# A change to a kernel

A Trainium2 kernel in raw Bass. Each change is traced through the code before it is run; then its result is given, and at the end why.

## The inputs

The reference program's inputs, by name, type and shape:

~~~text
L0_attn_x: float32 [2, 2048, 256]
L0_attn_Wq: float32 [256, 256]
L0_attn_Wk: float32 [256, 256]
L0_attn_Wv: float32 [256, 256]
L0_attn_Wo: float32 [256, 256]
L0_attn_ln_g: float32 [256]
L0_attn_ln_b: float32 [256]
L0_attn_head_scales: float32 [8]
L0_attn_head_dirs: float32 [8, 3]
L0_ffn_wqkv: float32 [2, 256, 1536]
L0_ffn_q_scale: float32 [2, 64]
L0_ffn_k_scale: float32 [2, 64]
L0_ffn_wo: float32 [2, 512, 256]
L0_ffn_ln_g: float32 [2, 256]
L0_ffn_ln_b: float32 [2, 256]
L0_ffn_w1: float32 [2, 256, 1364]
L0_ffn_b1: float32 [2, 1364]
L0_ffn_w2: float32 [2, 682, 256]
L0_ffn_b2: float32 [2, 256]
L0_c: float32 [2, 256]
L0_wmod: float32 [256, 1536]
~~~

## The kernel

This version passes the check below. Parts that the changes do not touch are left out, as marked.

~~~python
import math
from contextlib import ExitStack
import numpy as np
import concourse.bass as bass
from concourse import mybir
from concourse.bass import ds
F32 = mybir.dt.float32
F32R = mybir.dt.float32r
BF16 = mybir.dt.bfloat16
ALU = mybir.AluOpType
ACT = mybir.ActivationFunctionType
AX = mybir.AxisListType
P = 128
B, T, C = 2, 2048, 256
NT = T // P
TILES = B * NT
CC = C // P
GT = 4
GTOK = GT * P
GROUPS = TILES // GT
GPB = GROUPS // B
H, D = 8, 32
BH = B * H
EPS = 1e-5
NEG = -1e30
DEPTH, LD, HID = 2, 64, 682
# ... lines 27 to 31 left out
PER_LAYER = 2 * CC + 2
WQKV_PIECE, WO_PIECE = CC + 1, 2 * CC + 1
START = 1
XS = NT + 1
class Counter:
    def __init__(self, eng, sem, per=0, turn=0, base=START):
        self.eng, self.sem, self.per, self.turn, self.base, self.n = eng, sem, per, turn, base, 0
    def link(self, ins):
        self.n += 1
        ins.then_inc(self.sem, 1)
        self.eng.wait_ge(self.sem, self.turn * self.per + (self.base + self.n))
    def closed(self):
        assert self.n == self.per, (self.n, self.per)
class Shared:
    def __init__(self, nc, ctx):
        self.sems = ctx
        sb, _, _ = allocators(nc, ctx, ctx)
        self.ident, self.ident_bf = sb("ident", [P, P]), sb("ident_bf", [P, P], BF16)
        self.half = sb("half", [P, 2 * H])
        self.mod = sb("mod", [P, B, 6, C])
        self.scales = sb("scales", [P, H])
        self.x3 = sb("x3", [P, B * XS, C])
        self.h1 = self.x3[:, 0:TILES, :]
# ... lines 55 to 62 left out
        self.x1 = nc.dram_tensor("x1", [B * T, C], F32).ap()
        self.pieces = nc.dram_tensor("weight_parts", [2, BH - 1, P, PIECE], F32).ap()
def allocators(nc, ctx, sems, prefix=""):
    def sb(name, shape, dt=F32):
        return ctx.enter_context(nc.sbuf_tensor(prefix + name, shape, dt))
    def ps(name, shape, dt=F32):
        return ctx.enter_context(nc.psum_tensor(prefix + name, shape, dt))
    def sem(name):
        return sems.enter_context(nc.semaphore(prefix + name))
    return sb, ps, sem
def prime(nc, sems, more=()):
    extra = dict(more)
    with nc.Block() as block:
        @block.sync
        def _(sp):
            for name, s in sems.items():
                sp.sem_inc(s, START + extra.get(name, 0))
def row_tiles(x):
    return x.rearrange("(t p) c -> p t c", p=P)
class FirstWeights:
    def __init__(self, nc, ctx, S):
        sb, _, sem = allocators(nc, ctx, S.sems)
# ... lines 85 to 90 left out
def setup_phase(nc, S, E, io):
    with ExitStack() as ctx:
        sb, ps, sem = allocators(nc, ctx, S.sems)
# ... lines 94 to 103 left out
        exp_done, wide_done, mod_done, chain = sem("exp_done"), sem("wide_done"), sem("mod_done"), sem("setup_chain")
# ... lines 105 to 161 left out
def ln_stats(dve, c, stats, mv, carrier, pieces):
    for t in range(GT):
        for k, piece in enumerate(pieces(t)):
            last = dve.bn_stats(stats[:, t, k, :], piece)
    c.link(last)
    dve.memset(carrier, 0.0)
    n = len(pieces(0))
    for t in range(GT):
        last = dve.bn_aggr(mv[:, t, :], stats[:, t, 0:n, :].rearrange("p k s -> p (k s)"))
    return last
def qkv_phase(nc, S, E, io):
    with ExitStack() as ctx:
        sb, ps, sem = allocators(nc, ctx, S.sems)
        w, cos, sin, ln_g, ln_b, dirs = E.w, E.cos, E.sin, E.ln_g, E.ln_b, E.dirs
        dirs_q = sb("dirs_q", [P, CC, H])
        xin = sb("xin", [P, GT, C])
        stats, mv = sb("stats", [P, GT, 1, 6]), sb("mv", [P, GT, 2])
        var, rstd = sb("var", [P, 2, GT]), sb("rstd", [P, 2, GT])
        xhat = sb("xhat", [P, GT, C])
        h_now = sb("h_now", [P, GT, C])
        carrier = sb("carrier", [P, 1])
# ... lines 183 to 192 left out
        x_in = sem("q_x_in")
# ... lines 194 to 197 left out
        with nc.Block() as block:
# ... lines 199 to 222 left out
            def _(act):
                def inputs(n):
                    for k in range(CC):
                        act.wait_ge(q["xt_ready"], CC * n + k + 1 + START)
                        act.wait_ge(q["v_ready"], 2 * n + START)
                        act.activation(xnt[:, k, :], tp[:, k, :], ACT.Identity, bias=ln_b[:, k:k + 1],
                                       scale=ln_g[:, k:k + 1]).then_inc(q["xnt_ready"], 1)
                    act.activation(S.h1[:, ds(n * GT, GT), :], h_now[:, :, :], ACT.Copy).then_inc(q["h_kept"], 1)
                def group(n, more):
                    for u in range(4):
                        act.wait_ge(q["rope_done"], 4 * n + u + 1 + START)
                        if u == 0:
                            act.wait_ge(q["parts_out"], 16 * 8 * n + START)
                        act.activation(hi[:, u // 2, u % 2, :], qk[:, u // 2, u % 2, :], ACT.Copy).then_inc(q["hi_done"], 1)
                        if u >= 2:
                            act.wait_ge(q["v_ready"], 2 * n + u - 1 + START)
                            act.activation(S.v[:, ds(n * GT + 2 * (u - 2), 2), :, :],
                                           v_ps[:, u - 2, :].rearrange("p (t h d) -> p t h d", t=2, h=H), ACT.Copy).then_inc(q["v_used"], 1)
                    for u in range(2):
                        if u and more:
                            inputs(n + 1)
                        act.wait_ge(q["dot_ready"], 2 * n + u + 1 + START)
                        if u == 0:
                            act.wait_ge(q["dots_out"], 16 * 2 * n + START)
                        act.activation(dots_sb[:, u, :], dot_ps[:, :], ACT.Copy).then_inc(q["dot_used"], 1)
# ... lines 248 to 253 left out
            def _(pe):
# ... lines 255 to 261 left out
                def group(n, more):
                    pe.wait_ge(q["xnt_ready"], CC * n + CC + START)
                    for u in range(4):
                        pe.wait_ge(q["qk_used"], 4 * n + u + 1 + START)
                        for rot in range(2):
                            c0 = (u // 2 * 2 + rot) * C + u % 2 * P
                            for k in range(CC):
                                last = pe.matmul(qk_ps[:, u % 2, rot, :], w[:, k, c0:c0 + P], xnt[:, k, :],
                                                 start=k == 0, stop=k == CC - 1)
                        last.then_inc(q["qk_ready"], 1)
                    for u in range(2):
                        if u == 0:
                            pe.wait_ge(q["v_used"], 2 * n + START)
                            pe.wait_ge(q["dot_used"], 2 * n + START)
                        for t in range(2):
                            for k in range(CC):
                                last = pe.matmul(v_ps[:, u, t * C:(t + 1) * C], xnt[:, k, (2 * u + t) * P:(2 * u + t + 1) * P],
                                                 w[:, k, 4 * C:5 * C], start=k == 0, stop=k == CC - 1)
                        last.then_inc(q["v_ready"], 1)
                    for u in range(2):
                        if u and more:
                            transposed(n + 1)
                        pe.wait_ge(q["v_used"], 2 * n + 1 + START)
                        pe.wait_ge(q["dot_used"], 2 * n + u + START)
                        pe.wait_ge(q["rope_done"], 4 * n + 2 * u + 2 + START)
                        for k in range(CC):
                            last = pe.matmul(dot_ps[:, :], (dirs_q if u == 0 else dirs)[:, k, :], qk[:, u, k, :],
                                             start=k == 0, stop=k == CC - 1)
                        last.then_inc(q["dot_ready"], 1)
# ... lines 291 to 296 left out
            def _(dve):
                LINKS = 5
                def mod(n, s):
                    return S.mod[:, ds(n // GPB, 1), s, :].to_broadcast([P, GT, C])
                def statistics(n):
                    c = Counter(dve, q["chain1"], LINKS, n)
                    dve.wait_ge(x_in, 16 * n + 16)
                    c.link(ln_stats(dve, c, stats, mv, carrier[:, :], lambda t: [xin[:, t, :]]))
                    dve.tensor_scalar(var[:, 0, :], mv[:, :, 1], EPS, None, ALU.add).then_inc(q["var1"], 1)
                def modulated(n):
# ... lines 307 to 310 left out
                    last.then_inc(q["x_used"], 1)
                    dve.wait_ge(q["x_used"], n + 1 + START)
                    c.link(dve.tensor_tensor(xhat[:, :, :], xhat[:, :, :], mod(n, 1), ALU.mult))
                def shifted(n):
                    c = Counter(dve, q["chain1"], LINKS, n, 3 + START)
                    dve.wait_ge(q["h_kept"], n + START)
                    dve.tensor_tensor(h_now[:, :, :], xhat[:, :, :], mod(n, 0), ALU.add).then_inc(q["h_ready"], 1)
                    dve.wait_ge(q["h_ready"], n + 1 + START)
                    c.link(ln_stats(dve, c, stats, mv, carrier[:, :], lambda t: [h_now[:, t, :]]))
                    dve.tensor_scalar(var[:, 1, :], mv[:, :, 1], EPS, None, ALU.add).then_inc(q["var2"], 1)
                def normed(n):
                    dve.wait_ge(q["rstd2"], n + 1 + START)
# ... lines 323 to 327 left out
                def rotate(n, u):
                    here = ds(n % GPB * GTOK, GTOK)
# ... lines 330 to 337 left out
                    dve.tensor_tensor(qk[:, u // 2, u % 2, :], rot_c[:, u % 2, :], rot_s[:, u % 2, :], ALU.add).then_inc(q["rope_done"], 1)
                def low_part(n, u):
                    dve.wait_ge(q["hi_done"], 4 * n + u + 1 + START)
                    dve.tensor_tensor(lo[:, u // 2, u % 2, :], qk[:, u // 2, u % 2, :], hi[:, u // 2, u % 2, :].bitcast(F32),
                                      ALU.subtract).then_inc(q["lo_done"], 1)
                def group(n, more):
                    if more:
                        statistics(n + 1)
                    for u, piece in enumerate((modulated, shifted, normed, None)):
                        rotate(n, u)
                        if u:
                            low_part(n, u - 1)
                        if more and piece:
                            piece(n + 1)
                    low_part(n, 3)
                dve.wait_ge(E.loaded, E.count)
                dve.tensor_scalar(dirs_q[:, :, :], dirs[:, :, :], math.sqrt(D), None, ALU.mult).then_inc(q["qk_used"], 2)
# ... lines 355 to 361 left out
def attention_phase(nc, S, io):
    NG = NT // GT
    A_TILES = [(it, c) for it in range(NT) for c in range(it // GT + 1)]
    NA = len(A_TILES)
    A_ALL = NA + 1
# ... lines 367 to 390 left out
    with ExitStack() as ctx:
        sb, ps, sem = allocators(nc, ctx, S.sems)
# ... lines 393 to 422 left out
        LOAD, SENT, OUT = 16 * 6, 16 * 3, 16 * NG
# ... lines 424 to 427 left out
        with nc.Block() as block:
            @block.sync
            def _(sp):
                def send(b, g, s):
                    evens = SENT * (NG // 2) * (b + 1) + START
                    sp.wait_ge(q["o_used"], b * NG + g + 1 + O0 + START)
                    for kind in range(2):
                        if kind and g == NG - 1:
                            sp.wait_ge(out_sent[0], evens)
                        sp.dma_start(raw[s][g * D:(g + 1) * D, kind, :], out_t[kind * HALF:kind * HALF + D, g % 2, :]).then_inc(out_sent[g % 2], 16)
                    sp.dma_start(S.sums[ds(b, 1), :, chunk(g)].rearrange("h k t -> (h k) t"),
                                 out_t[D:D + HALF + 1:HALF, g % 2, :]).then_inc(out_sent[g % 2], 16)
# ... lines 440 to 442 left out
                def geo_fetch(b, g):
                    sp.dma_start(geo[:, :, chunk(g)], S.geo[ds(b, 1), :, chunk(g)].to_broadcast([P, 2, GTOK])).then_inc(geo_in[g], 16)
                def sums_load(b):
                    flat = S.sums.rearrange("b k (p n) -> (b k p) n", p=HALF)
                    first, sent = b * P, SENT * (NG // 2) * (b + 1) + START
                    sp.wait_ge(out_sent[1], sent)
                    sp.dma_start(sums[:, :], flat[ds(first, P), :]).then_inc(q["sums_in"], 16)
                def shares_store(b):
                    flat = S.shares.rearrange("b k (p n) -> (b k p) n", p=HALF)
                    first = b * P
                    sp.wait_ge(q["shared"], b + 1 + START)
                    sp.dma_start(flat[ds(first, P), :], sums[:, :]).then_inc(q["shares_out"], 16)
                def shares_load(b):
                    flat = S.shares.rearrange("b k (p n) -> (b k p) n", p=HALF)
                    first = b * P
                    sp.wait_ge(q["shares_out"], 16 * (b + 1) + START)
                    for g in range(NG):
                        sp.dma_start(shares[g * D:(g + 1) * D, :, :], flat[ds(first, P), :].rearrange("(k g p) n -> g k (p n)", k=2, g=NG)[g:g + 1].to_broadcast([D, 2, GTOK])).then_inc(q["shares_in"], 16)
                def o_store(b):
                    first = [b // H * (NG * H) + b % H + g * H for g in range(NG)]
# ... lines 463 to 511 left out
                sp.wait_ge(q["chain"], CHAIN + START)
# ... lines 513 to 527 left out
            def _(pool):
# ... lines 529 to 538 left out
                def normalise(b, s):
                    for k in range(2):
                        pool.wait_ge(out_sent[k], SENT * (NG // 2) * (b + 1) + START)
                    pool.wait_ge(q["shares_in"], OUT * (b + 1) + START)
                    pool.tensor_tensor(raw[s][:, :, :], raw[s][:, :, :], shares[:, :, :], ALU.mult).then_inc(q["weighed"], 1)
                    pool.wait_ge(q["weighed"], b + 1 + START)
                    pool.wait_ge(q["o_out"], OUT * b + START)
                    pool.tensor_tensor(summed[:, :], raw[s][:, 0, :], raw[s][:, 1, :], ALU.add).then_inc(q["summed"], 1)
# ... lines 547 to 549 left out
                def turn(b, s, k, before, more):
# ... lines 551 to 555 left out
                    if before:
                        normalise(b - 1, (s - 1) % SETS)
# ... lines 558 to 562 left out
                normalise(BH - 1, (BH - 1) % SETS)
                pool.wait_ge(max_out, 16 * BH)
            @block.tensor
            def _(pe):
                def maxima(a, s, k, x):
                    count, first = a * A_ALL + x, isinstance(a, int) and a == 0
# ... lines 569 to 574 left out
                    if x >= 2 or not first:
# ... lines 576 to 580 left out
                    slot = a_ps[:, x % 2, :]
                    ins = pe.matmul(slot[:, 0:n], q3[s][0:ROWS, it * P:(it + 1) * P], k3[s][0:ROWS, c * GTOK:c * GTOK + n], start=True, stop=not diag)
                    if diag:
                        ins = pe.matmul(slot[:, n - P:n], S.ident_bf[:, :], mask_n[:, :], start=False, stop=True)
# ... lines 585 to 636 left out
            def _(act):
                def keep(b, g):
                    act.wait_ge(q["pv_done"], b * NB + last_of_group[g] + 1 + PV0 + START)
                    act.wait_ge(out_sent[g % 2], SENT * (b * (NG // 2) + g // 2) + START)
                    act.activation(out_t[0:HALF + VW, g % 2, :], o_ps[0:HALF + VW, g % 2, :], ACT.Copy).then_inc(q["o_used"], 1)
                def piece_high(k):
                    act.wait_ge(piece_in, 16 * k + 16)
                    act.activation(piece_hi[:, :], piece_lo[:, :].bitcast(F32), ACT.Copy).then_inc(q["piece_hi"], 1)
                def turn(b, before, more):
                    for s, (g, j) in enumerate(B_STEPS):
# ... lines 647 to 651 left out
                        if before and s == 2:
                            keep(b - 1, NG - 1)
                        for g0 in range(NG - 1):
                            if s == last_of_group[g0] + 3:
                                keep(b, g0)
# ... lines 657 to 659 left out
                act.activation(kp_t[:, :, :], turned_ps, ACT.Copy).then_inc(q["kp_kept"], 1)
                turn(0, False, True)
                with act.Fori(1, BH - 1) as b:
                    turn(b, True, True)
                turn(BH - 1, True, False)
                keep(BH - 1, NG - 1)
            @block.vector
            def _(dve):
                def maxima(a, s):
# ... lines 669 to 678 left out
                    if s == NA - 1:
                        dve.wait_ge(q["a_used"], count + 1 + START)
                        c = Counter(dve, q["max_chain"], 3, a)
                        c.link(dve.tensor_reduce(row_max[:, :], chunk_max[:, :, :], AX.X, ALU.max))
                        c.link(dve.tensor_scalar(max_parts[:, 0:NT], row_max[:, :], -1.0, None, ALU.mult))
                        c.link(dve.scalar_tensor_tensor(max_parts[:, NT:2 * NT], row_max[:, :], -1.0,
                                                        max_parts[:, 0:NT].bitcast(F32), ALU.mult, ALU.subtract))
                        c.closed()
                        dve.tensor_copy(row_max[:, 0:1], row_max[:, 0:1]).then_inc(q["parts_ready"], 1)
                def exponents(b, i):
# ... lines 689 to 694 left out
                    ins = dve.scalar_tensor_tensor(out[:, off:GTOK], geo[:, 1, at], kp_t[:, j, ds(b, 1)].rearrange("p o -> p o"),
                                                   geo[:, 0, at], ALU.add, ALU.mult)
                    if j >= GT * g:
# ... lines 698 to 700 left out
                        ins = dve.tensor_tensor(out[:, off:off + P], out[:, off:off + P], later[:, :], ALU.min)
                    ins.then_inc(q["geo_ready"], 1)
                def piece_low(k):
                    dve.wait_ge(q["piece_hi"], k + 1 + START)
                    dve.tensor_tensor(piece_lo[:, :], piece_lo[:, :].bitcast(F32), piece_hi[:, :].bitcast(F32), ALU.subtract).then_inc(q["piece_lo"], 1)
                def invert(b):
# ... lines 707 to 709 left out
                    dve.tensor_scalar(sums[:, :], sums[:, :], share[:, ds(b % H, 1)].rearrange("p o -> p o"), None, ALU.mult).then_inc(q["shared"], 1)
# ... lines 711 to 715 left out
                                    maxima(b + 1, x)
                        for i in (2 * p + 2, 2 * p + 3):
                            if i < NB:
                                exponents(b, i)
                            elif more:
                                exponents(b + 1, i - NB)
                        if before and p == 11:
                            invert(b - 1)
                        if more and p == 16:
                            piece_low(b)
                for s in range(SETS):
                    dve.memset(k3[s][MAXROW:ALLROWS, :].bitcast(F32), 1.0).then_inc(q["setup"], 1)
                    dve.memset(vx[s][:, :, D:VW], 1.0).then_inc(q["setup"], 1)
                dve.memset(chunk_max[:, :, :], -3.0e38).then_inc(q["cleared"], 1)
                dve.memset(o_ps[:, :, :], 0.0).then_inc(q["setup"], 1)
                dve.tensor_scalar(share[0:HALF, :], S.scales[0:HALF, :], -1.0, 1.0, ALU.mult, ALU.add)
                dve.tensor_copy(share[HALF:P, :], S.scales[HALF:P, :])
                dve.wait_ge(q["dots_in"], 16 + START)
                c = Counter(dve, q["chain"], CHAIN)
                qp, kp = dots[:, 0, :], dots[:, 1, :]
                c.link(dve.tensor_tensor_scan(top, kp, kp, -3.0e38, ALU.max, ALU.max))
                c.link(dve.tensor_tensor_scan(low, kp, kp, 3.0e38, ALU.min, ALU.min))
                c.link(dve.scalar_tensor_tensor(top, qp, 0.0, top, ALU.is_ge, ALU.mult))
                c.link(dve.scalar_tensor_tensor(low, qp, 0.0, low, ALU.is_lt, ALU.mult))
                c.link(dve.scalar_tensor_tensor(top, top, -1.0, low, ALU.mult, ALU.subtract))
                c.closed()
                dve.wait_ge(q["cleared"], 1 + START)
                dve.wait_ge(masks_in, 16 * 3)
                for x in range(A_ALL):
                    maxima(0, x)
                dve.wait_ge(q["kp_kept"], 1 + START)
                exponents(0, 0)
                exponents(0, 1)
# ... lines 749 to 754 stand in the diff
    S.local = {n: sem("l_" + n) for n in (
        "w wo tables folded setup ht_low ht_ready ht_done x_ready sq_done norm_done inv_done rot_done q_sum k_sum k_done "
        "q_tr k_tr q_t_done k_t_done v_done s_ready top_done max_link p_done den_link pn_done pt_ready "
        "pt_done pv_done o_done y_ready y_read norm_link").split()}
    S.masks_in = sem("masks_in")
    S.local_in = [sem(f"l_h_in{k}") for k in range(2)]
    S.ff = {n: sem("f_" + n) for n in (
        "w w1 h_in h_used var rstd chain hn_done tr_ready ht_done ag_ready gate_done act_done y_ready y_link y_done hi_done lo_done act_hi act_lo").split()}
class LayerWeights:
    def __init__(self, nc, ctx):
        sb, _, _ = allocators(nc, ctx, ctx)
        self.w = sb("w_local", [P, 2, CC, 3 * INNER], F32R)
        self.wo = sb("wo_local", [P, KIN, C])
        self.table, self.scale = sb("table", [P, 4, NT, LD]), sb("qk_scale", [P, 4, LD])
        self.w1 = sb("w1", [P, 2, CC, 2 * HID], F32R)
        self.b1, self.b2 = sb("b1", [P, 2, HC]), sb("b2", [P, 1, C])
        self.lg, self.lb = sb("lg", [P, CC]), sb("lb", [P, CC])
    def load_local(self, eng, S, io, layer):
        first, q = layer * PER_LAYER, S.local
        for part in range(2):
            eng.dma_start(self.w[:, part, :, :].bitcast(F32), S.pieces[part, ds(first + WQKV_PIECE, CC)].rearrange("k p n -> p k n")).then_inc(q["w"], 16)
        for k in range(4):
            eng.dma_start(self.table[:, k, :, :].rearrange("p t d -> p (t d)"), io["xpos"][k]).then_inc(q["tables"], 16)
            eng.dma_start(self.scale[:, k, :], io["qk_scale"][ds(layer, 1), k, :].to_broadcast([P, LD])).then_inc(q["tables"], 16)
        eng.dma_start(self.wo[:, :, :].rearrange("p k n -> p (k n)"), io["pieces"][ds(first + WO_PIECE, 1), :, 0:KIN * C].rearrange("o p n -> p (o n)")).then_inc(q["wo"], 16)
    def load_up(self, eng, S, io, layer):
        for part in range(2):
            eng.dma_start(self.w1[:, part, :, :].bitcast(F32), S.pieces[part, ds(layer * PER_LAYER + W1_PIECE, CC), :, 0:2 * HID].rearrange("k p n -> p k n")).then_inc(S.ff["w1"], 16)
        eng.dma_start(self.b1[:, :, :].rearrange("p a k -> p (a k)"), io["b1"][ds(layer, 1)].rearrange("l p n -> p (l n)")).then_inc(S.ff["w1"], 16)
        eng.dma_start(self.b2[:, 0, :], io["b2"][ds(layer, 1), :].to_broadcast([P, C])).then_inc(S.ff["w1"], 16)
        eng.dma_start(self.lg[:, :], io["lg"][ds(layer, 1)].rearrange("l p k -> p (l k)")).then_inc(S.ff["w1"], 16)
        eng.dma_start(self.lb[:, :], io["lb"][ds(layer, 1)].rearrange("l p k -> p (l k)")).then_inc(S.ff["w1"], 16)
# ... lines 787 to 890 stand in the diff
def load_shifted(eng, dst, stream, first_slot, n, signal):
    half = C // 2
    eng.dma_start(dst[:, :, 0:half], stream[:, ds(first_slot, n), 0:half]).then_inc(signal, 16)
    eng.dma_start(dst[1:P, :, half:C], stream[0:P - 1, ds(first_slot, n), half:C]).then_inc(signal, 16)
    eng.dma_start(dst[0:1, :, half:C], stream[P - 1:P, ds(first_slot - 1, n), half:C]).then_inc(signal, 16)
def local_attention_phase(nc, S, W, io, layer):
    with ExitStack() as ctx:
        sb, ps, sem = allocators(nc, ctx, S.sems)
        w, wo, table, scale = W.w, W.wo, W.table, W.scale
        mask_even = sb("mask_even", [P, NT // 2, 2 * P], BF16)
        mask_odd = sb("mask_odd", [P, 1, 2 * P], BF16)
        h = sb("h_in", [P, 2, 1, C])
        ht = sb("ht", [P, 2, CC, P], F32R)
        sq = sb("sq", [P, 2 * H, LD])
        norm2, inv = sb("norm2", [P, 2 * H]), sb("inv", [P, 2, 2 * H])
        rot_c, rot_s = sb("rot_c2", [P, 2, H, LD]), sb("rot_s2", [P, 2, H, LD])
        qk = sb("qk_nat", [P, 2, H, LD])
        q_t = sb("q_t", [P, 2, PAIRS, P])
        k_t = sb("k_t", [P, PAIRS, 2, P])
        v = sb("v_ring", [P, 2, INNER])
        top, bias = sb("top2", [P, H]), sb("bias2", [P, H])
        den, rden = sb("den", [P, H]), sb("rden", [P, H])
        probs = sb("probs2", [P, H, 2 * P])
        pt = sb("pt", [P, 2, 4, P])
        o_t = sb("o_t2", [P, PAIRS, P])
        in_ps = ps("in_ps", [P, 3, 512])
        pt_ps = ps("pt_ps", [P, 2, 512])
        s_ps = ps("s_ps", [P, 2, 512])
        o_ps = ps("o_ps2", [P, 512])
        q, h_in = S.local, S.local_in
        def at(t):
            return layer * TILES + t
        LAST = TILES - 1
        def tiles(eng, body):
            with eng.Fori(0, TILES // 2 - 1) as i:
                for p in range(2):
                    body(2 * i + p, p, 2)
            body(LAST - 1, 0, 1)
            body(LAST, 1, 0)
        with nc.Block() as block:
            @block.sync
            def _(sp):
                load_shifted(sp, h[:, 0, :, :], S.x2, slot(0), 1, h_in[0])
                load_shifted(sp, h[:, 1, :, :], S.x2, slot(1), 1, h_in[1])
                with sp.Fori(1, TILES // 2) as i:
                    for p in range(2):
                        sp.wait_ge(q["ht_ready"], at(2 * i + p) - 1 + START)
                        load_shifted(sp, h[:, p, :, :], S.x2, slot(2 * i + p), 1, h_in[p])
            PARTS = ((0, 0), (0, 1), (1, 0))
            @block.tensor
            def _(pe):
# ... lines 942 to 947 left out
                def make_product(u, j):
# ... lines 949 to 956 left out
                    for i, (k, (a, b)) in enumerate(steps):
# ... lines 958 to 965 left out
                def scores(t, p, x):
                    if x == 1:
                        pe.wait_ge(q["y_read"], at(t) + START)
                    pe.wait_ge(q["p_done"], 4 * at(t) + x - 1 + P0 + START)
                    mask = mask_odd[:, :, :] if p else mask_even[:, ds(t // 2 % (NT // 2), 1), :]
                    bank = s_ps[:, x % 2, :]
                    pe.matmul(bank.rearrange("p (a n) -> p a n", a=2), S.ident_bf[:, :], mask.to_broadcast([P, 2, 2 * P]), start=True, stop=False)
# ... lines 973 to 997 left out
                def project(t):
                    pe.wait_ge(q["p_done"], 4 * at(t) + 4 + P0 + START)
                    pe.wait_ge(q["o_done"], at(t) + 1 + START)
                    for x in range(KIN):
                        last = pe.matmul(s_ps[:, 1, 0:C], o_t[:, x, :], wo[:, x, :], start=x == 0, stop=x == KIN - 1)
                    last.then_inc(q["y_ready"], 1)
                def tile(t, p, more):
# ... lines 1005 to 1023 left out
                    project(t)
# ... lines 1025 to 1038 left out
            def _(act):
                def make_input(u):
                    act.wait_ge(q["ht_ready"], at(u) + 1 + START)
                    act.wait_ge(q["x_ready"], 3 * at(u) + START)
                    act.activation(ht[:, 0, :, :].rearrange("p k n -> p (k n)"), in_ps[:, 1, 0:CC * P], ACT.Copy).then_inc(q["ht_done"], 1)
# ... lines 1044 to 1048 left out
                def make_values(u, p):
                    act.wait_ge(q["x_ready"], 3 * at(u) + 3 + START)
                    act.wait_ge(q["pv_done"], 4 * at(u) + P0 + START)
                    act.activation(v[:, p, :], in_ps[:, 2, :], ACT.Copy).then_inc(q["v_done"], 1)
                def make_keys(u, p):
                    act.wait_ge(q["k_tr"], at(u) + 1 + START)
                    act.activation(k_t[:, :, p, :], pt_ps[:, 1, :].rearrange("p (x n) -> p x n", x=PAIRS), ACT.Copy).then_inc(q["k_t_done"], 1)
                def exponentials(t, p, x):
                    act.wait_ge(q["top_done"], 4 * at(t) + x + 1 + START)
                    for a in range(2):
                        hd = 2 * x + a
                        last = act.activation(probs[:, hd, :], s_ps[:, x % 2, a * 2 * P:(a + 1) * 2 * P], ACT.Exp,
                                              bias=bias[:, hd:hd + 1], scale=inv[:, p, hd:hd + 1], accum_out=den[:, hd:hd + 1])
                    last.then_inc(q["p_done"], 1)
                def copy_probs(t, x):
                    act.wait_ge(q["pt_ready"], 4 * at(t) + x + 1 + START)
                    act.wait_ge(q["pv_done"], 4 * at(t) + x - 1 + P0 + START)
                    act.activation(pt[:, x % 2, :, :].rearrange("p s n -> p (s n)"), pt_ps[:, x % 2, :], ACT.Copy).then_inc(q["pt_done"], 1)
                def tile(t, p, more):
# ... lines 1068 to 1077 left out
                    act.wait_ge(q["pv_done"], 4 * at(t) + 4 + P0 + START)
                    act.wait_ge(q["y_ready"], at(t) + START)
                    act.activation(o_t[:, :, :].rearrange("p x n -> p (x n)"), o_ps[:, :], ACT.Copy).then_inc(q["o_done"], 1)
# ... lines 1081 to 1094 left out
            def _(dve):
                def make_low_input(u):
                    dve.wait_ge(q["ht_done"], at(u) + 1 + START)
                    dve.tensor_tensor(ht[:, 1, :, :].rearrange("p k n -> p (k n)"), in_ps[:, 1, 0:CC * P],
                                      ht[:, 0, :, :].rearrange("p k n -> p (k n)").bitcast(F32), ALU.subtract).then_inc(q["ht_low"], 1)
                def make_rotated(u, g):
# ... lines 1101 to 1107 left out
                    half = LD // 2
                    dve.tensor_tensor(rot_c[:, g, :, :], x, table[:, 2 * g, row, :].to_broadcast([P, H, LD]), ALU.mult)
# ... lines 1110 to 1113 left out
                def make_norms(u):
                    dve.wait_ge(q["sq_done"], at(u) + 1 + START)
                    dve.wait_ge(q["inv_done"], at(u) + START)
                    dve.tensor_reduce(norm2[:, :], sq[:, :, :], AX.X, ALU.add).then_inc(q["norm_link"], 1)
                    dve.wait_ge(q["norm_link"], at(u) + 1 + START)
                    dve.tensor_scalar(norm2[:, :], norm2[:, :], 1e-24, None, ALU.max).then_inc(q["norm_done"], 1)
                def make_keys(u, p):
                    dve.wait_ge(q["k_sum"], at(u) + 1 + START)
                    dve.wait_ge(q["inv_done"], at(u) + 1 + START)
                    dve.tensor_tensor(qk[:, 1, :, :], qk[:, 1, :, :], inv[:, p, H:2 * H].unsqueeze(2).to_broadcast([P, H, LD]), ALU.mult).then_inc(q["k_done"], 1)
# ... lines 1124 to 1129 left out
                def maxima(t, p, x):
# ... lines 1131 to 1136 left out
                    dve.scalar_tensor_tensor(bias[:, hs], top[:, hs], -1.0, inv[:, p, hs], ALU.mult, ALU.mult).then_inc(q["top_done"], 1)
                def normalise(t, x):
                    dve.wait_ge(q["p_done"], 4 * at(t) + x + 1 + P0 + START)
                    dve.reciprocal(rden[:, 2 * x:2 * x + 2], den[:, 2 * x:2 * x + 2]).then_inc(q["den_link"], 1)
                    dve.wait_ge(q["den_link"], 4 * at(t) + x + 1 + START)
                    for hd in (2 * x, 2 * x + 1):
                        last = dve.tensor_scalar(probs[:, hd, :], probs[:, hd, :], rden[:, hd:hd + 1], None, ALU.mult)
                    last.then_inc(q["pn_done"], 1)
                def tile(t, p, more):
# ... lines 1146 to 1165 left out
                    here = ds(slot(t), 1)
                    dve.tensor_tensor(S.x3[:, here, :], s_ps[:, 1:2, 0:C], S.x2[:, here, :], ALU.add).then_inc(q["y_read"], 1)
# ... lines 1168 to 1174 left out
                for k in range(4):
                    dve.tensor_tensor(table[:, k, :, :], table[:, k, :, :], scale[:, k:k + 1, :].to_broadcast([P, NT, LD]), ALU.mult).then_inc(q["folded"], 1)
# ... lines 1177 to 1186 left out
            def _(pool):
                def make(u, p):
                    pool.wait_ge(q["rot_done"], 2 * at(u) + 1 + START)
                    pool.wait_ge(q["q_tr"], at(u) + START)
                    pool.tensor_tensor(qk[:, 0, :, :], rot_c[:, 0, :, :], rot_s[:, 0, :, :], ALU.add).then_inc(q["q_sum"], 1)
                    pool.wait_ge(q["norm_done"], at(u) + 1 + START)
                    pool.tensor_tensor(inv[:, p, :], norm2[:, :], S.half[:, :], ALU.pow).then_inc(q["inv_done"], 1)
                    pool.wait_ge(q["rot_done"], 2 * at(u) + 2 + START)
                    pool.wait_ge(q["k_tr"], at(u) + START)
                    pool.tensor_tensor(qk[:, 1, :, :], rot_c[:, 1, :, :], rot_s[:, 1, :, :], ALU.add).then_inc(q["k_sum"], 1)
# ... lines 1197 to 1201 left out
def feed_forward_phase(nc, S, W, io, layer):
    with ExitStack() as ctx:
        sb, ps, sem = allocators(nc, ctx, S.sems)
# ... lines 1205 to 1209 left out
        stats, mv, rstd = sb("stats3", [P, GT, 1, 6]), sb("mv3", [P, GT, 2]), sb("rstd3", [P, GT])
        carrier = sb("carrier3", [P, 1])
# ... lines 1212 to 1217 left out
        y_ps = ps("y_ps3", [P, GT, C])
# ... lines 1219 to 1224 left out
        with nc.Block() as block:
            @block.sync
            def _(sp):
                load_shifted(sp, h[:, :, :], S.x3, slot(0), GT, q["h_in"])
                first = layer * PER_LAYER
                for part in range(2):
                    sp.dma_start(w2[:, part, :, :].rearrange("p k n -> p (k n)").bitcast(F32), S.pieces[part, ds(first + W2_PIECE, 1)].rearrange("o p n -> p (o n)")).then_inc(q["w"], 16)
# ... lines 1232 to 1236 left out
            def _(pe):
# ... lines 1238 to 1244 left out
                def up(n):
                    pe.wait_ge(q["lo_done"], CC * at(n) + CC + START)
                    for x in range(HC):
                        pe.wait_ge(q["act_done"], at(n) * HC + x - 1 + P0 + START)
# ... lines 1249 to 1255 left out
                def down(n):
                    pe.wait_ge(q["w"], W2_ALL * (layer + 1) + START)
                    pe.wait_ge(q["y_link"], at(n) + START)
                    for t in range(GT):
                        for x in range(HC):
                            if t == 0:
                                pe.wait_ge(q["act_lo"], at(n) * HC + x + 1 + P0 + START)
# ... lines 1263 to 1275 left out
            def _(act):
                def normed(n):
                    for k in range(CC):
                        act.wait_ge(q["tr_ready"], CC * at(n) + CC + START)
                        act.activation(ht[:, k, :], tr_ps[:, k, :], ACT.Identity, bias=lb[:, k:k + 1], scale=lg[:, k:k + 1]).then_inc(q["ht_done"], 1)
                    for k in range(CC):
                        act.wait_ge(q["ht_done"], CC * at(n) + k + 1 + START)
                        act.wait_ge(q["ag_ready"], at(n) * HC + START)
                        act.activation(ht_parts[:, 0, k, :], ht[:, k, :], ACT.Copy).then_inc(q["hi_done"], 1)
                def high_part(n, x):
                    act.wait_ge(q["act_done"], at(n) * HC + x + 1 + P0 + START)
                    act.wait_ge(q["y_ready"], at(n) + START)
                    act.activation(act_t[0:ROWS[x], 0, x, :], gate[0:ROWS[x], x % 2, :], ACT.Copy).then_inc(q["act_hi"], 1)
                def gates(n):
                    for x in range(HC):
                        act.wait_ge(q["ag_ready"], at(n) * HC + x + 1 + START)
                        act.wait_ge(q["act_lo"], at(n) * HC + x - 1 + P0 + START)
                        r = ROWS[x]
                        act.activation(gate[0:r, x % 2, :], ag_ps[0:r, x % 2, 1, :], ACT.Gelu, bias=b1[0:r, 1, x:x + 1]).then_inc(q["gate_done"], 1)
# ... lines 1295 to 1305 left out
            def _(pool):
                with pool.Fori(0, GROUPS) as n:
                    pool.wait_ge(q["var"], at(n) + 1 + START)
                    pool.tensor_tensor(rstd[:, :], rstd[:, :], S.half[:, 0:GT], ALU.pow).then_inc(q["rstd"], 1)
            @block.vector
            def _(dve):
                def statistics(n):
# ... lines 1313 to 1315 left out
                    dve.tensor_scalar(rstd[:, :], mv[:, :, 1], EPS, None, ALU.add).then_inc(q["var"], 1)
                    c.closed()
                def norm(n):
                    dve.wait_ge(q["rstd"], at(n) + 1 + START)
# ... lines 1320 to 1324 left out
                    dve.memset(carrier[:, :], 0.0).then_inc(q["h_used"], 1)
                def gated(n, x):
                    dve.wait_ge(q["gate_done"], at(n) * HC + x + 1 + START)
                    r = ROWS[x]
                    dve.scalar_tensor_tensor(gate[0:r, x % 2, :], ag_ps[0:r, x % 2, 0, :], b1[0:r, 0, x:x + 1], gate[0:r, x % 2, :],
                                             ALU.add, ALU.mult).then_inc(q["act_done"], 1)
                def low_part(n, x):
                    r = ROWS[x]
                    dve.wait_ge(q["act_hi"], at(n) * HC + x + 1 + START)
                    dve.tensor_tensor(act_t[0:r, 1, x, :], gate[0:r, x % 2, :], act_t[0:r, 0, x, :].bitcast(F32), ALU.subtract).then_inc(q["act_lo"], 1)
                def input_low(n):
                    for k in range(CC):
                        dve.wait_ge(q["hi_done"], CC * at(n) + k + 1 + START)
                        dve.tensor_tensor(ht_parts[:, 1, k, :], ht[:, k, :], ht_parts[:, 0, k, :].bitcast(F32), ALU.subtract).then_inc(q["lo_done"], 1)
                def residual(n):
                    dve.wait_ge(q["y_ready"], at(n) + 1 + START)
                    here = ds(slot(n * GT), GT)
                    dve.tensor_tensor(S.x2[:, here, :], y_ps[:, :, :], b2[:, :, :].to_broadcast([P, GT, C]), ALU.add).then_inc(q["y_link"], 1)
                    dve.wait_ge(q["y_link"], at(n) + 1 + START)
                    dve.tensor_tensor(S.x2[:, here, :], S.x2[:, here, :], S.x3[:, here, :], ALU.add).then_inc(q["y_done"], 1)
                def group(n, more):
                    for x in range(HC):
                        gated(n, x)
                        if x:
                            low_part(n, x - 1)
                        if more and x == 0:
                            statistics(n + 1)
                        if more and x == 2:
                            norm(n + 1)
                    low_part(n, HC - 1)
                    if more:
                        input_low(n + 1)
                    residual(n)
# ... lines 1358 to 1365 left out
def output_phase(nc, S, io, out):
    with ExitStack() as ctx:
        sb, ps, sem = allocators(nc, ctx, S.sems)
        y, x1 = sb("y_out", [P, 2, GT, C]), sb("x1_in", [P, 2, GT, C])
        x1_in = [sem(f"o_x1_in{k}") for k in range(2)]
        link, ready = sem("o_link"), sem("o_ready")
        sent = [sem(f"o_sent{k}") for k in range(2)]
        prime(nc, dict(enumerate((link, ready, *sent))), ((1, P0),))
        with nc.Block() as block:
            @block.vector
            def _(dve):
                def group(n, p):
                    dve.wait_ge(sent[p], 16 * (n // 2) + START)
                    dve.tensor_tensor(y[:, p, :, :], S.x2[:, ds(slot(n * GT), GT), :],
                                      S.mod[:, ds(n // GPB, 1), 5, :].to_broadcast([P, GT, C]), ALU.mult).then_inc(link, 1)
                    dve.wait_ge(link, n + 1 + START)
                    dve.wait_ge(x1_in[p], 16 * (n // 2) + 16)
                    dve.tensor_tensor(y[:, p, :, :], y[:, p, :, :], x1[:, p, :, :], ALU.add).then_inc(ready, 1)
# ... lines 1384 to 1404 left out
def program(nc, io, out):
    with ExitStack() as ctx:
        S = Shared(nc, ctx)
        with nc.sbuf_tensor("values", [P, TILES, H, D], F32) as S.v:
# ... lines 1409 to 1413 left out
        S.x2 = ctx.enter_context(nc.sbuf_tensor("x2", [P, B * XS, C], F32))
        W = LayerWeights(nc, ctx)
# ... lines 1416 to 1427 left out
def xpos_tables():
    f = np.float32
    half = np.arange(0, LD, 2, dtype=f)
# ... lines 1431 to 1435 left out
    scale = (base[None, :] ** power[:, None]).astype(f)
# ... lines 1437 to 1440 left out
def host_arrays(x):
    half = D // 2
# ... lines 1443 to 1478 left out
    own, before, none = later, np.ascontiguousarray(np.where(np.arange(P)[None, :] < np.arange(P)[:, None], NEG, 0.0)), np.full((P, P), NEG)
# ... lines 1480 to 1487 left out
    io = {k: nc.dram_tensor("in_" + k, a.shape, mybir.dt.from_np(a.dtype), kind="ExternalInput").ap() for k, a in arrays.items()}
# ... lines 1489 to 1492 left out
~~~

## The check

Each version is built for the chip and then run in the instruction-level simulator with its race detector on. The run must end, and the outputs must be finite and agree with the reference within bounds. A version can fail by a data race, a semaphore race, a deadlock, NaN or inf, wrong values, a read of memory that it has not written, or a refusal by the build. The simulator fills memory that was never written with NaN and refuses most reads of bytes that still belong to an earlier tile.

## Change 1, to the kernel above

~~~diff
--- before.py
+++ after.py
@@ -749,6 +749,7 @@
                 turns(dve, turn)
                 invert(BH - 1)
 P0 = 1
+PRIMES = (("l_p_done", P0), ("l_pv_done", P0), ("f_act_done", P0), ("f_act_lo", P0), ("p_x2_done", P0), ("p_x1_ready", P0), ("p_normed", P0))
 def slot(t):
     return t + t // NT + 1
 def layer_semaphores(S, sem):
@@ -787,104 +788,144 @@
 def projection_phase(nc, S, W, io):
     with ExitStack() as ctx:
         sb, ps, sem = allocators(nc, ctx, S.sems)
-        w = sb("w_out", [P, CC, C])
+        w, w_gated = sb("w_out", [P, CC, C]), sb("w_gated", [P, B, CC, C])
         ot = sb("ot", [P, 2, CC, GTOK])
         xin = sb("x_again", [P, 2, GT, C])
-        y, normed = sb("y_sum", [P, GT, C]), sb("normed", [P, GT, C])
-        stats, mv, rstd = sb("stats2", [P, GT, 1, 6]), sb("mv2", [P, GT, 2]), sb("rstd2", [P, GT])
-        carrier = sb("carrier2", [P, 1])
-        y_ps = ps("y_ps", [P, GT, C])
+        normed = sb("normed", [P, 2, GT, C])
+        stats, mv, rstd = sb("stats2", [P, GT, 1, 6]), sb("mv2", [P, 2, GT, 2]), sb("rstd2", [P, 2, GT])
+        offset, carrier = sb("offset", [P, 2, GT]), sb("carrier2", [P, 1])
+        y_ps = ps("y_ps", [P, 2, GT, C])
         o_in, x_in = ([sem(f"p_{n}_in{k}") for k in range(2)] for n in "ox")
-        names = "w x1_out x1_kept normed scaled x2_done mm_done y_read x_used var rstd chain".split()
+        names = "w w_ready x1_out x_gated x_added x1_ready mm_done var rstd offset_ready normed scaled x2_done chain".split()
         q = {n: sem("p_" + n) for n in names}
         primed = {"p_" + n: s for n, s in q.items()} | {"l_" + n: s for n, s in S.local.items()} | {"f_" + n: s for n, s in S.ff.items()}
-        prime(nc, primed | dict(enumerate((*S.local_in, *o_in, *x_in))), (("l_p_done", P0), ("l_pv_done", P0), ("f_act_done", P0), ("f_act_lo", P0)))
+        prime(nc, primed | dict(enumerate((*S.local_in, *o_in, *x_in))), PRIMES)
+        def x1(n):
+            return S.h1[:, ds(n * GT, GT), :]
+        def mod(n, s):
+            return S.mod[:, ds(n // GPB, 1), s, :].to_broadcast([P, GT, C])
+        def groups(eng, body):
+            with eng.Fori(0, GROUPS // 2) as i:
+                for p in range(2):
+                    body(2 * i + p, p)
         with nc.Block() as block:
             @block.sync
             def _(sp):
                 sp.dma_start(w[:, :, :], io["w_out"].rearrange("(k p) n -> p k n", p=P)).then_inc(q["w"], 16)
-                def fetch(n, p, first):
-                    if not first:
-                        sp.wait_ge(q["mm_done"], n - 1 + START)
+                def fetch_x(n, p):
+                    sp.dma_start(xin[:, p, :, :], row_tiles(io["x"])[:, ds(n * GT, GT), :]).then_inc(x_in[p], 16)
+                def fetch_o(n, p):
                     for k in range(CC):
                         sp.dma_start(ot[:, p, k, :], S.o_t[ds(n * H + k * 4, 4), :, :].rearrange("h d t -> (h d) t")).then_inc(o_in[p], 16)
-                    if not first:
-                        sp.wait_ge(q["x_used"], n - 1 + START)
-                    sp.dma_start(xin[:, p, :, :], row_tiles(io["x"])[:, ds(n * GT, GT), :]).then_inc(x_in[p], 16)
                 def send(n):
-                    sp.wait_ge(q["x1_kept"], n + 1 + START)
-                    sp.dma_start(row_tiles(S.x1)[:, ds(n * GT, GT), :], S.h1[:, ds(n * GT, GT), :]).then_inc(q["x1_out"], 16)
+                    sp.wait_ge(q["x1_ready"], n + 1 + P0 + START)
+                    sp.dma_start(row_tiles(S.x1)[:, ds(n * GT, GT), :], x1(n)).then_inc(q["x1_out"], 16)
                 for p in range(2):
-                    fetch(p, p, True)
+                    fetch_x(p, p)
+                    fetch_o(p, p)
                 with sp.Fori(1, GROUPS // 2) as i:
                     for p in range(2):
-                        fetch(2 * i + p, p, False)
-                        send(2 * i + p - 2)
+                        n = 2 * i + p
+                        sp.wait_ge(q["x_added"], n - 1 + START)
+                        fetch_x(n, p)
+                        sp.wait_ge(q["mm_done"], n - 1 + START)
+                        fetch_o(n, p)
+                        send(n - 2)
                 for p in range(2):
                     send(GROUPS - 2 + p)
                 sp.wait_ge(q["x1_out"], 16 * GROUPS + START)
             @block.scalar
             def _(act):
-                def keep(n):
-                    act.wait_ge(q["x_used"], n + 1 + START)
-                    act.activation(S.h1[:, ds(n * GT, GT), :], y[:, :, :], ACT.Copy).then_inc(q["x1_kept"], 1)
-                keep(0)
-                keep(1)
+                def normalise(n, p):
+                    act.wait_ge(q["offset_ready"], n + 1 + START)
+                    act.wait_ge(q["x2_done"], n - 1 + P0 + START)
+                    for t in range(GT):
+                        last = act.activation(normed[:, p, t, :], S.h1[:, ds(n * GT + t, 1), :].rearrange("p t c -> p (t c)"), ACT.Identity,
+                                              bias=offset[:, p, t:t + 1], scale=rstd[:, p, t:t + 1])
+                    last.then_inc(q["normed"], 1)
                 W.load_local(act, S, io, 0)
-                with act.Fori(2, GROUPS) as n:
-                    keep(n)
+                groups(act, normalise)
             @block.gpsimd
             def _(pool):
-                with pool.Fori(0, GROUPS) as n:
+                def add_x(n, p):
+                    pool.wait_ge(x_in[p], 16 * (n // 2 + 1) + START)
+                    pool.wait_ge(q["x_gated"], n + 1 + START)
+                    pool.tensor_tensor(x1(n), x1(n), xin[:, p, :, :], ALU.add).then_inc(q["x_added"], 1)
+                def scale(n, p):
                     pool.wait_ge(q["var"], n + 1 + START)
-                    pool.tensor_tensor(rstd[:, :], rstd[:, :], S.half[:, 0:GT], ALU.pow).then_inc(q["rstd"], 1)
-                    def mod(s):
-                        return S.mod[:, ds(n // GPB, 1), s, :].to_broadcast([P, GT, C])
-                    pool.wait_ge(q["normed"], n + 1 + START)
-                    pool.tensor_tensor(normed[:, :, :], normed[:, :, :], mod(4), ALU.mult).then_inc(q["scaled"], 1)
+                    pool.tensor_tensor(rstd[:, p, :], rstd[:, p, :], S.half[:, 0:GT], ALU.pow).then_inc(q["rstd"], 1)
+                def shift(n, p):
                     pool.wait_ge(q["scaled"], n + 1 + START)
-                    pool.tensor_tensor(S.x2[:, ds(slot(n * GT), GT), :], normed[:, :, :], mod(3), ALU.add).then_inc(q["x2_done"], 1)
+                    pool.tensor_tensor(S.x2[:, ds(slot(n * GT), GT), :], normed[:, p, :, :], mod(n, 3), ALU.add).then_inc(q["x2_done"], 1)
+                add_x(0, 0)
+                add_x(1, 1)
+                scale(0, 0)
+                with pool.Fori(0, GROUPS // 2 - 1) as i:
+                    for p in range(2):
+                        n = 2 * i + p
+                        add_x(n + 2, p)
+                        scale(n + 1, 1 - p)
+                        shift(n, p)
+                scale(GROUPS - 1, 1)
+                shift(GROUPS - 2, 0)
+                shift(GROUPS - 1, 1)
             @block.tensor
             def _(pe):
-                pe.wait_ge(q["w"], 16 + START)
-                def group(n, p):
+                def project(n, p, b):
                     pe.wait_ge(o_in[p], 16 * CC * (n // 2 + 1) + START)
-                    pe.wait_ge(q["y_read"], n + START)
+                    pe.wait_ge(q["x1_ready"], n - 1 + P0 + START)
                     for t in range(GT):
                         for k in range(CC):
-                            last = pe.matmul(y_ps[:, t, :], ot[:, p, k, t * P:(t + 1) * P], w[:, k, :], start=k == 0, stop=k == CC - 1)
+                            last = pe.matmul(y_ps[:, p, t, :], ot[:, p, k, t * P:(t + 1) * P], w_gated[:, b, k, :], start=k == 0, stop=k == CC - 1)
                     last.then_inc(q["mm_done"], 1)
-                with pe.Fori(0, GROUPS // 2) as i:
-                    for p in range(2):
-                        group(2 * i + p, p)
+                pe.wait_ge(q["w_ready"], 1 + START)
+                for b in range(B):
+                    with pe.Fori(b * GPB // 2, (b + 1) * GPB // 2) as i:
+                        for p in range(2):
+                            project(2 * i + p, p, b)
             @block.vector
             def _(dve):
+                def gate_x(n):
+                    dve.tensor_tensor(x1(n), x1(n), mod(n, 2), ALU.mult).then_inc(q["x_gated"], 1)
+                def residual(n, p):
+                    c = Counter(dve, q["chain"], 2, n)
+                    dve.wait_ge(q["normed"], n - 1 + P0 + START)
+                    dve.wait_ge(q["x_added"], n + 1 + START)
+                    dve.wait_ge(q["mm_done"], n + 1 + START)
+                    dve.tensor_tensor(x1(n), x1(n), y_ps[:, p, :, :], ALU.add).then_inc(q["x1_ready"], 1)
+                    dve.wait_ge(q["x1_ready"], n + 1 + P0 + START)
+                    dve.memset(carrier[:, :], 0.0)
+                    c.link(ln_stats(dve, c, stats, mv[:, p, :, :], carrier[:, :],
+                                    lambda t: [S.h1[:, ds(n * GT + t, 1), :].rearrange("p t c -> p (t c)")]))
+                    dve.tensor_scalar(rstd[:, p, :], mv[:, p, :, 1], EPS, None, ALU.add).then_inc(q["var"], 1)
+                    c.closed()
+                def centre(n, p):
+                    dve.wait_ge(q["rstd"], n + 1 + START)
+                    dve.scalar_tensor_tensor(offset[:, p, :], mv[:, p, :, 0], -1.0, rstd[:, p, :], ALU.mult, ALU.mult).then_inc(q["offset_ready"], 1)
+                def modulate(n, p):
+                    dve.wait_ge(q["normed"], n + 1 + P0 + START)
+                    dve.tensor_tensor(normed[:, p, :, :], normed[:, p, :, :], mod(n, 4), ALU.mult).then_inc(q["scaled"], 1)
                 dve.memset(S.x2[:, 0, :], 0.0)
                 dve.memset(S.x2[:, XS, :], 0.0)
-                def group(n, p):
-                    c = Counter(dve, q["chain"], 4, n)
-                    here = S.h1[:, ds(n * GT, GT), :]
-                    dve.wait_ge(q["mm_done"], n + 1 + START)
-                    dve.wait_ge(q["x1_kept"], n + START)
-                    dve.tensor_tensor(y[:, :, :], y_ps[:, :, :], here, ALU.add).then_inc(q["y_read"], 1)
-                    dve.wait_ge(q["y_read"], n + 1 + START)
-                    c.link(dve.tensor_tensor(y[:, :, :], y[:, :, :], S.mod[:, ds(n // GPB, 1), 2, :].to_broadcast([P, GT, C]), ALU.mult))
-                    dve.wait_ge(x_in[p], 16 * (n // 2 + 1) + START)
-                    dve.tensor_tensor(y[:, :, :], y[:, :, :], xin[:, p, :, :], ALU.add).then_inc(q["x_used"], 1)
-                    dve.wait_ge(q["x_used"], n + 1 + START)
-                    c.link(ln_stats(dve, c, stats, mv, carrier[:, :], lambda t: [y[:, t, :]]))
-                    dve.tensor_scalar(rstd[:, :], mv[:, :, 1], EPS, None, ALU.add).then_inc(q["var"], 1)
-                    dve.wait_ge(q["rstd"], n + 1 + START)
-                    dve.wait_ge(q["x2_done"], n + START)
-                    for t in range(GT):
-                        last = dve.tensor_scalar(normed[:, t, :], y[:, t, :], mv[:, t, 0:1], rstd[:, t:t + 1], ALU.subtract, ALU.mult)
-                    last.then_inc(q["normed"], 1)
-                    dve.wait_ge(q["normed"], n + 1 + START)
-                    c.link(dve.memset(carrier[:, :], 0.0))
-                    c.closed()
-                with dve.Fori(0, GROUPS // 2) as i:
+                gate_x(0)
+                gate_x(1)
+                dve.wait_ge(q["w"], 16 + START)
+                for b in range(B):
+                    last = dve.tensor_tensor(w_gated[:, b, :, :], w[:, :, :], S.mod[:, b:b + 1, 2, :].to_broadcast([P, CC, C]), ALU.mult)
+                last.then_inc(q["w_ready"], 1)
+                residual(0, 0)
+                with dve.Fori(0, GROUPS // 2 - 1) as i:
                     for p in range(2):
-                        group(2 * i + p, p)
+                        n = 2 * i + p
+                        gate_x(n + 2)
+                        centre(n, p)
+                        residual(n + 1, 1 - p)
+                        modulate(n, p)
+                centre(GROUPS - 2, 0)
+                residual(GROUPS - 1, 1)
+                modulate(GROUPS - 2, 0)
+                centre(GROUPS - 1, 1)
+                modulate(GROUPS - 1, 1)
 PAIRS = H // 2
 KIN = INNER // P
 SHIFT_DMAS = 3
~~~

### Trace

1. Hunks in order.
 - `PRIMES` adds an extra +1 for `p_x2_done`, `p_x1_ready` and `p_normed`.
 - Buffers: `w_gated` is new; `y` goes; `normed`, `mv`, `rstd` and `y_ps` get two sets; `offset` is new.
 - Semaphores: `x1_kept`, `y_read`, `x_used` go; `w_ready`, `x_gated`, `x_added`, `x1_ready`, `offset_ready` come.
 - Sync: `fetch_x` and `fetch_o` are split and `send` waits on `x1_ready`.
 - Scalar: `keep` is replaced by `normalise`, and `W.load_local` moves to the front.
 - Pool: `add_x`, `scale`, `shift`.
 - Tensor: `project` uses `w_gated[:, b]`.
 - Vector: `gate_x`, `residual`, `centre`, `modulate`, software pipelined.

2. Arithmetic. The old form is (o·w + h1)·g + x. The new form is h1·g (`gate_x`), + x (`add_x`), + o·(w·g) (`residual`). The gate is mod row 2 along the output columns, and `S.mod[:, b:b + 1, 2, :].to_broadcast([P, CC, C])` multiplies columns of w, so the sums agree. `offset` is mean·(-1)·rstd, and Identity with scale rstd and bias offset gives (x - mean)·rstd. Rows 4 and 3 follow as before. GROUPS is 8 and GPB is 4, so the tensor loops run i = 0..1 for b = 0 (n = 0..3) and i = 2..3 for b = 1 (n = 4..7), matching `n // GPB`.

3. Do the primes fit the waits? `prime` adds START + P0 = 2 to the three named semaphores, and the keys are formed as `"p_" + n`, so the names match. Tensor waits `x1_ready >= n + 1`: n = 0 needs 1, n = 1 needs 2, both present; n = 2 needs 3, which is residual(0). n = 7 needs 8, residual(5). `send(n)` waits n + 3, which is residual(n). Scalar's `x2_done >= n + 1` means shift(n-2). `modulate` waits `normed >= n + 3`, which is normalise(n) itself. All line up.

4. PSUM. `y_ps` is 2·4·256·4 = 8192 bytes a partition, four banks of eight; set 0 takes two and set 1 takes two. project(2) writes set 0 only after residual(0) has read it. While residual(n) reads set p, the tensor engine can only be on n+1, in the other set, since project(n+2) needs residual(n). Two t share a bank and each begins with `start`, but the PSUM page of the Trainium skill says that the flag clears bits and not data, and the first t's sum is finished by then because matmuls go in order. Each matmul writes 1 KiB, inside one bank. `residual` takes one PSUM input and one SBUF input, which is legal.

5. The in-place x1(n). The order is gate_x, `x_gated` (value n + 2), add_x, `x_added`, residual, `x1_ready`. Each reader waits: pool waits n + 2 on `x_gated`, vector n + 2 on `x_added`. The vector engine then waits on its own `x1_ready` before `bn_stats`, which matters because the skill's VectorE page says that issue order does not make a same-engine read after write safe. Scalar reads x1(n) after `offset_ready`, later than residual(n). `send` only reads. Nobody writes x1(n) again in this phase, and the last `x1_out` wait closes the stores.

6. Statistics. Is the single `stats` buffer overwritten early? `bn_aggr` of group n ends in `c.link`, which waits `chain >= 2n + 3`; the next `bn_stats` comes later. Two links per group agree with `Counter(dve, q["chain"], 2, n)` and `closed`. The carrier memset in residual and the one in `ln_stats` are parted by the inner link's wait, and the previous group's by the outer link. `mv[:, p]` is read for var after that outer link.

7. Reuse of `mv[p]`, `rstd[p]`, `offset[p]`. residual(n) overwrites the set of n-2. Its wait `normed >= n + 1` means normalise(n-2) is complete, and that engine read rstd and offset. centre(n-2) read mv before incrementing `offset_ready`, which precedes normalise(n-2). The pool's pow on that set preceded centre through `rstd`. centre(n) writes `offset[p]` after residual(n), so it is covered too. rstd written by pool is read by scalar through `rstd`, centre and `offset_ready`.

8. `normed[p]`: scalar writes after shift(n-2); modulate works in place after `normed`; shift reads after `scaled`. First trips n = 0 and 1 touch fresh sets. Slots 0 and 17 of x2, cleared by vector, are disjoint from the slots 1..16 and 18..33 written by shift.

9. `w_gated`: vector waits for w's load at 17, makes two products, and the last one increments `w_ready`. Does that cover the first product? The skill's PSUM page describes the VectorE queue as strict FIFO, and the increment fires on the second's completion; the next op starts after the pipe empties, so b = 0 is written too. Tensor waits 2 and reads afterwards.

10. DMA buffers. fetch_x(2) needs `x_added >= 2`, add_x(0); fetch_x(7) needs 7, add_x(5). fetch_o(2) needs `mm_done >= 2`, project(0). One fetch per set is in flight, and the waits ask for the whole total: 16·(n//2+1)+1 and 32·(n//2+1)+1.

11. Deadlock, first trips. Vector: gate 0, gate 1, weights, residual(0), which needs add_x(0) and project(0). Pool: add_x(0), add_x(1), scale(0), then add_x(2), needing gate_x(2), which vector issues straight after residual(0), and fetch_x(2), which needs only add_x(0). Then centre(0) has scale(0); residual(1) needs add_x(1) and project(1); scale(1) follows; modulate(0) needs normalise(0), which needs centre(0); shift(0) follows.
 Next trip: add_x(3) needs gate_x(3) and fetch_x(3), behind send(0), so residual(0). residual(2) needs add_x(2) and project(2), ready.
 Middle, n = 4: add_x(6) needs fetch_x(6), behind send(3), and residual(3) ran at vector's trip n = 2. Clear.
 Tail: the loops end at n = 5, with add_x(7) and scale(6) done. Then centre(6), residual(7), scale(7), modulate(6), shift(6), centre(7), normalise(7), modulate(7), shift(7). No cycle.

12. Space and early loads. Growth is 4096 for `w_gated` and about 80 bytes of small buffers, since `normed` doubling offsets `y`. The feed-forward phase holds the same W plus larger buffers, so the growth is small. `W.load_local` now issues first; its targets are no operand of this phase, and its DRAM sources belong to an earlier phase whose final waits are left out. The old waits ahead of it concerned x1 only, so they ordered none of that.

13. Weighing. No fault was found. The riskiest new access is scalar's read of `rstd[p]` and `offset[p]` against vector's overwrite two groups later, closed by `dve.wait_ge(q["normed"], n - 1 + P0 + START)`. What remains is the builder's handling of more register expressions in the unrolled loops. The forecast is a pass.

Verdict before the run: it passes the check (chance of passing: 86 in 100).

### Result

The version passed the check.

## Why change 1 passed

A near version failed with a data race:

~~~text
RaceCondition: Single-core race (core 0)
READ(x3) without proper synchronization with prior op WRITE(x3) which is DVE instruction #2081, but this READ is only synchronized with DVE instructions through #2080.
Prior Instruction I-8371 : DVE TensorTensor wait:S[p_mm_done]>=2 out=[dt.float32@x3_set:[[8704, 128], [1, 1024]]] in=[dt.float32@x3_set:[[8704, 128], [1, 1024]], dt.float32@y_ps_set:[[2048, 128], [1, 1024]]] op=AluOpType.add  update:S[p_x1_ready]++1
Current Instruction I-8374 : DVE BNStats out=[dt.float32@stats2_set:[[24, 128], [1, 6]]] in=[dt.float32@x3_set:[[8704, 128], [1, 256]]] 
~~~

From that version to this one:

~~~diff
--- before.py
+++ after.py
@@ -819,5 +819,5 @@
                         sp.dma_start(ot[:, p, k, :], S.o_t[ds(n * H + k * 4, 4), :, :].rearrange("h d t -> (h d) t")).then_inc(o_in[p], 16)
                 def send(n):
-                    sp.wait_ge(q["x1_ready"], n + 1 + START)
+                    sp.wait_ge(q["x1_ready"], n + 1 + P0 + START)
                     sp.dma_start(row_tiles(S.x1)[:, ds(n * GT, GT), :], x1(n)).then_inc(q["x1_out"], 16)
                 for p in range(2):
@@ -894,5 +894,5 @@
                     dve.wait_ge(q["mm_done"], n + 1 + START)
                     dve.tensor_tensor(x1(n), x1(n), y_ps[:, p, :, :], ALU.add).then_inc(q["x1_ready"], 1)
-                    dve.wait_ge(q["x1_ready"], n + 1 + START)
+                    dve.wait_ge(q["x1_ready"], n + 1 + P0 + START)
                     dve.memset(carrier[:, :], 0.0)
                     c.link(ln_stats(dve, c, stats, mv[:, p, :, :], carrier[:, :],
~~~

The place most easily broken is the same-engine read in `residual`: the add writes `x1(n)` and `bn_stats` reads it with only a carrier memset between. `x1_ready` is primed to START + P0 = 2, so residual(n)'s increment takes it to n + 3. The line that holds is `dve.wait_ge(q["x1_ready"], n + 1 + P0 + START)`, which asks for exactly n + 3.

The near version waited without P0, for n + 2. For n = 0 that is 2, the primed value; for later n the previous group's add supplies it. The wait therefore never covered its own add. The message names the pair: TensorTensor I-8371, waiting `S[p_mm_done]>=2` (n = 0), writes `x3` and raises `p_x1_ready`; BNStats I-8374 reads `x3`, ordered with DVE only through #2080, while the write is #2081.

The deciding rule, that vector issue order does not make a read after write safe, is the skill's VectorE page; the message enforces it, and the counts come from the code.

`send(n)` had the same omission: its wait was met by the prime or by residual(n-1), so the store likely could have run ahead of the add (not run).

On a chip. No chip run of this version is shown, and a pass in the simulator leaves that open.

The trace in hindsight. The forecast was right. Step 3 with step 5 decided it: the prime of 2, and the vector engine's own wait on `x1_ready` before `bn_stats`; step 3's `send(n)` count of n + 3 holds too.

Step 9 is false in "the next op starts after the pipe empties". The VectorE page says that an op which is not held starts earlier, and the two products start in the same quadrant. Its conclusion stands on queue order, and the message counts DVE order cumulatively ("through #2080").

The other numbers recount correctly. Step 12's "its DRAM sources belong to an earlier phase" holds for `S.pieces` only: `load_local` also reads `io["xpos"]`, `io["qk_scale"]` and `io["pieces"]`, which are kernel inputs. Step 12 rested on left-out lines for the feed-forward buffers and for the earlier phase's final waits. The pass settles the build's space, and in the simulator the loads' order and the absence of deadlock.

To carry over. When a semaphore gains an extra primed increment, recount every wait on it, including the engine's wait on its own write: a wait one short is met by the prime or by the previous group, and VectorE issue order does not protect the read.
